# A change to a kernel

A Trainium2 kernel in Tile. Each change is traced through the code before it is run; then its result is given, and at the end why.

## The inputs

From the reference program:

~~~python
kernel_name = 'mk_cond_resid_d4_seqx_r2_0e01d8'
~~~

The reference program's inputs, by name, type and shape:

~~~text
x: float32 [128, 128, 512]
itok_B_0_7: int32 [128]
condB_deltat: float32 [128]
itok_B_0_63: int32 [128]
itok_B_0_8: int32 [128]
L0_cond_weight: float32 [8, 512, 512]
L0_cond_bias: float32 [8, 512]
L1_cond_amplitudes: float32 [64]
L1_cond_frequencies: float32 [64]
L2_cond_W: float32 [64, 512, 512]
L2_cond_b: float32 [64, 512]
L3_cond_W1: float32 [10, 512, 128]
L3_cond_b1: float32 [10, 128]
L3_cond_W2: float32 [10, 128, 512]
L3_cond_b2: float32 [10, 512]
L3_cond_gamma: float32 [10, 512]
L3_cond_beta: float32 [10, 512]
~~~

## The kernel

This version passes the check below.

~~~python
import math
from contextlib import ExitStack
import concourse.bass as bass
import concourse.tile as tile
from concourse import mybir
from concourse.bass import ds
from concourse.masks import make_identity
from concourse._compat import with_exitstack
F32 = mybir.dt.float32
F32R = mybir.dt.float32r
I32 = mybir.dt.int32
AF = mybir.ActivationFunctionType
ALU = mybir.AluOpType
ENG = mybir.EngineType
PSUM = bass.MemoryType.PSUM
P = 128
NB = 128
H = 512
C = 4
F = 64
LW = 2 * H + 1
NSUB = 8
NCAT = 64
NL = 10
LN_EPS = 1e-5
IN_RANGE = "the ids are clamped on the chip, and a slot is a rank among the samples"
@with_exitstack
def kernel_body(
    ctx: ExitStack,
    tc: tile.TileContext,
    xT: bass.AP,
    ids: bass.AP,
    times: bass.AP,
    w0: bass.AP,
    b0: bass.AP,
    w2: bass.AP,
    b2: bass.AP,
    lw_in: bass.AP,
    c2: bass.AP,
    gamma: bass.AP,
    beta: bass.AP,
    out: bass.AP,
):
    nc = tc.nc
    const = ctx.enter_context(tc.tile_pool(name="const", bufs=1))
    dram = ctx.enter_context(tc.tile_pool(name="dram", bufs=1, space=bass.MemoryType.DRAM))
    wraw = ctx.enter_context(tc.tile_pool(name="wraw", bufs=3))
    xin = ctx.enter_context(tc.tile_pool(name="xin", bufs=1))
    ident = const.tile([P, P], F32, name="ident")
    mhalf = const.tile([P, 1], F32, name="mhalf")
    m1T = const.tile([P, NB], F32, name="m1T")
    ccT = const.tile([P, NB, C], F32, name="ccT")
    slot = const.tile([5, NB], I32, name="slot")
    idk = const.tile([NB, 5], I32, name="idk")
    w0s = const.tile([P, NSUB * C * 2 * H], F32R, name="w0s")
    lw = const.tile([P, LW], F32, name="lw")
    gd = const.tile([P, 2, H], F32, name="gd")
    rows_d = dram.tile([NB, H], F32, name="rows_d")
    cs_d = dram.tile([NB, 3, F], F32, name="cs_d")
    gd_d = dram.tile([NL, 2, H], F32, name="gd_d")
    tops = (NB - 1, NSUB - 1, NCAT - 1, NL - 1, 1)
    def diag(w, k, eng=nc.gpsimd):
        blk = bass.AP(tensor=w.tensor, offset=w.offset + 2 * k * P, ap=[list(w.ap[0]), [H + P, 2], [1, P]])
        idn = bass.AP(tensor=ident.tensor, offset=ident.offset, ap=[list(ident.ap[0]), [0, 2], [1, P]])
        eng.tensor_tensor(blk, blk, idn, ALU.add)
    S = [dict() for _ in range(NB + 1)]
    def val_of(j, i, eng):
        return nc.values_load(
            slot[j : j + 1, i : i + 1],
            engines=[eng],
            min_val=0,
            max_val=tops[j],
            skip_runtime_bounds_check_because=IN_RANGE,
        )
    def load_x(i):
        S[i]["x"] = xin.tile([P, C, P], F32, name="x", bufs=2)
        b = val_of(0, i, ENG.SP)
        nc.sync.dma_start(out=S[i]["x"], in_=xT[ds(b, 1)].rearrange("o p c t -> p (o c) t"))
    def load_cs(i):
        S[i]["cs"] = xin.tile([P, 3, F], F32, name="cs", bufs=2)
        nc.sync.dma_start(out=S[i]["cs"], in_=cs_d[i : i + 1].to_broadcast([P, 3, F]))
    def load_w2(i, k):
        w = wraw.tile([P, 2, H], F32, name="w")
        if k == 0:
            S[i]["cat"] = val_of(2, i, ENG.SP)
        nc.sync.dma_start(out=w, in_=w2[ds(S[i]["cat"], 1), k].rearrange("o p c h -> p (o c) h"))
        S[i]["w", k] = w
    def load_row(i):
        S[i]["row"] = xin.tile([P, H], F32, name="row")
        nc.sync.dma_start(out=S[i]["row"], in_=rows_d[i : i + 1].to_broadcast([P, H]))
    def load_b0(i):
        S[i]["b0"] = xin.tile([P, H], F32, name="b0")
        b = val_of(1, i, ENG.SP)
        nc.sync.dma_start(out=S[i]["b0"], in_=b0[ds(b, 1)].to_broadcast([P, H]))
    def turn_sin(i):
        d = S[i]
        d["xs"] = xin.tile([P, C, P], F32, name="xs")
        sn = d["cs"][:, 1:3, :].rearrange("p t f -> p (t f)")
        nc.gpsimd.tensor_tensor(d["xs"], d["x"], bcast(sn, C), ALU.mult)
    def turn_cos(i):
        d = S[i]
        xv = d["x"].rearrange("p c (t f) -> p (c t) f", t=2)
        nc.gpsimd.tensor_tensor(xv, xv, bcast(d["cs"][:, 0, :], 2 * C), ALU.mult)
    def bcast(a, n):
        return bass.AP(tensor=a.tensor, offset=a.offset, ap=[list(a.ap[0]), [0, n], list(a.ap[-1])])
    def turn_sum(i):
        d = S[i]
        xs = d["xs"]
        swp = bass.AP(tensor=xs.tensor, offset=xs.offset + F, ap=[list(xs.ap[0]), [P, C], [-F, 2], [1, F]])
        xv = d["x"].rearrange("p c (t f) -> p c t f", t=2)
        nc.vector.tensor_tensor(xv, xv, swp, ALU.add)
    def xsplit_h(i):
        d = S[i]
        d["xth"] = xin.tile([P, C, P], F32R, name="xth")
        nc.scalar.copy(d["xth"], d["x"])
    def xsplit_l(i):
        d = S[i]
        d["xtl"] = xin.tile([P, C, P], F32R, name="xtl")
        nc.vector.tensor_tensor(d["xtl"], d["x"], d["xth"].bitcast(F32), ALU.subtract)
    lrow = [lw[0:NL, j * H : (j + 1) * H] for j in range(2)]
    NQ = 2 * NSUB
    RING = 7
    WARM, WARM_Q = 11, 11
    with tc.tile_pool(name="pro", bufs=1) as pro, tc.tile_pool(
        name="prop", bufs=1, space=PSUM
    ) as prop, tc.manual_schedule():
        raws = {}
        def ring():
            return pro.tile([P, 2, H], F32, name="w0raw", bufs=RING)
        def w0_load(q):
            raws[q] = ring()
            nc.sync.dma_start(out=raws[q], in_=w0[q // 2, q % 2])
        def w0_part(q):
            return w0s[:, ds(q * 4 * H, 4 * H)].rearrange("p (c t h) -> p c t h", c=2, t=2)
        def w0_high(q):
            diag(raws[q], q % 2, nc.gpsimd if 8 <= q < 13 else nc.vector)
            nc.scalar.copy(w0_part(q)[:, :, 0, :], raws[q])
        def w0_low(q):
            raw, dst = raws.pop(q), w0_part(q)
            eng = nc.gpsimd if q == 4 else nc.vector
            eng.tensor_tensor(dst[:, :, 1, :], raw, dst[:, :, 0, :].bitcast(F32), ALU.subtract)
        idt = pro.tile([NB, 3 + NB], I32, name="idt")
        nc.sync.dma_start(out=idt, in_=ids)
        daf = pro.tile([NB, 1 + 2 * F], F32, name="daf")
        nc.scalar.dma_start(out=daf, in_=times)
        dtc, amp, freq = daf[:, 0:1], daf[:, 1 : 1 + F], daf[:, 1 + F :]
        for q in range(RING):
            w0_load(q)
        iot = pro.tile([P, NB], F32, name="iot")
        nc.gpsimd.iota(iot, [[1, NB]], base=0, channel_multiplier=0, allow_small_or_imprecise_dtypes=True)
        val = pro.tile([NB, 5], F32, name="val")
        nc.gpsimd.iota(val[:, 0:1], [[0, 1]], base=0, channel_multiplier=1, allow_small_or_imprecise_dtypes=True)
        nc.gpsimd.memset(mhalf, -0.5)
        make_identity(nc, ident)
        dtb = pro.tile([NB, F], F32, name="dtb")
        nc.vector.tensor_scalar(dtb, iot[:, 0:F], 0.0, dtc, ALU.mult, ALU.add)
        pw = pro.tile([NB, F], F32, name="pw")
        nc.gpsimd.tensor_tensor(pw, amp, dtb, ALU.pow)
        krow = pro.tile([P, NB], F32, name="krow")
        nc.vector.tensor_scalar(krow, idt[:, 3:], 0, NL - 1, ALU.max, ALU.min)
        nc.vector.scalar_tensor_tensor(krow, krow, float(NB), iot, ALU.mult, ALU.add)
        for j in range(3):
            nc.vector.tensor_scalar(val[:, j + 1 : j + 2], idt[:, j : j + 1], 0, tops[j + 1], ALU.max, ALU.min)
        kcol = pro.tile([NB, 2], F32, name="kcol")
        nc.vector.tensor_scalar(kcol[:, 1:2], val[:, 3:4], float(NB), None, ALU.mult)
        nc.vector.tensor_tensor(kcol[:, 0:1], kcol[:, 1:2], val[:, 0:1], ALU.add)
        cnt = pro.tile([NB, 2], F32, name="cnt")
        for j in range(2):
            less = pro.tile([NB, NB], F32, name="less", bufs=2)
            nc.vector.tensor_scalar(less, krow, kcol[:, j : j + 1], None, ALU.is_lt)
            nc.vector.tensor_reduce(cnt[:, j : j + 1], less, mybir.AxisListType.X, ALU.add)
        hot = pro.tile([NB, NB], F32, name="hot")
        nc.vector.tensor_scalar(hot, iot, cnt[:, 0:1], None, ALU.is_equal)
        nc.vector.tensor_tensor(val[:, 4:5], cnt[:, 0:1], cnt[:, 1:2], ALU.is_equal)
        sp = prop.tile([5, NB], F32, name="sp")
        nc.tensor.matmul(sp, lhsT=val, rhs=hot, start=True, stop=True)
        cp = prop.tile([NB, 5], F32, name="cp")
        nc.tensor.matmul(cp, lhsT=hot, rhs=val, start=True, stop=True)
        ang = pro.tile([NB, F], F32, name="ang")
        kk = pro.tile([NB, F], F32, name="kk")
        red = pro.tile([NB, F], F32, name="red")
        nred = pro.tile([NB, 2, F], F32, name="nred")
        sn = pro.tile([NB, 2, F], F32, name="sn")
        t3 = pro.tile([NB, 3, F], F32, name="t3")
        m1 = pro.tile([NB, 2, F], F32, name="m1")
        csl = pro.tile([NB, 3 * F], F32, name="csl")
        def angles():
            nc.vector.tensor_scalar(ang, freq, dtc, None, ALU.mult)
            magic = 12582912.0
            nc.vector.tensor_scalar(kk, ang, 1.0 / (2.0 * math.pi), magic, ALU.mult, ALU.add)
            nc.vector.tensor_scalar(kk, kk, magic, None, ALU.subtract)
            nc.vector.scalar_tensor_tensor(red, kk, -6.28125, ang, ALU.mult, ALU.add)
            nc.vector.scalar_tensor_tensor(red, kk, -(2.0 * math.pi - 6.28125), red, ALU.mult, ALU.add)
            pim = 3.1415925
            nc.vector.tensor_scalar(red, red, pim, -pim, ALU.min, ALU.max)
            nc.vector.tensor_scalar(nred[:, 0, :], red, -1.0, None, ALU.mult)
            nc.vector.tensor_tensor(nred[:, 0, :], red, nred[:, 0, :], ALU.max)
            nc.vector.tensor_scalar(nred[:, 1, :], nred[:, 0, :], -1.0, math.pi / 2.0, ALU.mult, ALU.add)
        def tables():
            nc.vector.tensor_tensor(t3[:, 1, :], sn[:, 0, :], pw, ALU.mult)
            nc.vector.tensor_tensor(t3[:, 0, :], sn[:, 1, :], pw, ALU.mult)
            nc.vector.tensor_scalar(t3[:, 2, :], t3[:, 1, :], -1.0, None, ALU.mult)
            nc.vector.tensor_scalar(t3[:, 0, :], t3[:, 0, :], 1.0, None, ALU.add)
            nc.vector.tensor_tensor(m1[:, 0, :], t3[:, 0, :], t3[:, 1, :], ALU.subtract)
            nc.vector.tensor_tensor(m1[:, 1, :], t3[:, 0, :], t3[:, 1, :], ALU.add)
        def tables_by_slot():
            rt = prop.tile([P, 3 * F + NB], F32, name="rt")
            cst, mst = rt[:, 0 : 3 * F], rt[:, 3 * F :]
            nc.tensor.matmul(cst, lhsT=hot, rhs=t3.rearrange("p t f -> p (t f)"), start=True, stop=True)
            nc.tensor.matmul(mst, lhsT=m1.rearrange("p t f -> p (t f)"), rhs=hot, start=True, stop=True)
            nc.scalar.copy(csl, cst)
            nc.sync.dma_start(out=cs_d.rearrange("b t f -> b (t f)"), in_=csl)
            nc.scalar.copy(m1T, mst)
        def gather(j, src, k):
            nc.gpsimd.indirect_dma_start(
                gd[:, j, :], None, src, bass.IndirectOffsetOnAxis(ap=idk[:, k : k + 1], axis=0)
            )
        w0_high(0)
        w0_high(1)
        nc.vector.tensor_copy(slot, sp)
        nc.vector.tensor_copy(idk, cp)
        for q in range(NQ):
            if q < 12:
                w0_high(q + 2)
            w0_low(q)
            if q == 13:
                w0_high(14)
                w0_high(15)
            if q + RING < NQ:
                w0_load(q + RING)
            if q == 0:
                angles()
            if q == 2:
                nc.scalar.activation(sn[:, 0, :], red, AF.Sin)
                nc.scalar.activation(sn[:, 1, :], nred[:, 1, :], AF.Sin)
                for j, src in enumerate((beta, c2)):
                    nc.sync.dma_start(out=lrow[j], in_=src)
                nc.sync.dma_start(out=gd_d[:, 0, :], in_=gamma)
            if q == 3:
                tables()
            if q == 4:
                tables_by_slot()
                load_x(0)
                nc.gpsimd.tensor_tensor(lrow[0], lrow[0], lrow[1], ALU.subtract)
            if q == 6:
                load_cs(0)
                nc.sync.dma_start(out=gd_d[:, 1, :], in_=lrow[0])
                load_cs(1)
            if q == 8:
                load_x(1)
                load_w2(0, 0)
                load_b0(0)
                load_w2(0, 1)
            if q == 9:
                gather(0, b2, 2)
            if q == 10:
                gather(1, c2, 3)
                turn_sin(0)
                turn_cos(0)
                turn_sin(1)
                turn_cos(1)
                nc.gpsimd.tensor_tensor(gd[:, 0, :], gd[:, 0, :], gd[:, 1, :], ALU.add)
            if q == 13:
                turn_sum(0)
                xsplit_h(0)
        xsplit_l(0)
        warm = prop.tile([P, H], F32, name="warm")
        for n in range(WARM):
            nc.tensor.matmul(
                warm, lhsT=w0s[:, ds(WARM_Q * 4 * H, P)], rhs=w0s[:, ds(WARM_Q * 4 * H + H, H)], start=True, stop=True
            )
    def rows_out(i):
        nc.sync.dma_start(out=rows_d, in_=gd[:, 0, :])
    act = ctx.enter_context(tc.tile_pool(name="act", bufs=1))
    psum = ctx.enter_context(tc.tile_pool(name="psum", bufs=1, space=PSUM))
    def c2_columns(i):
        tp = psum.tile([P, C, P], F32, name="pt")
        for c in range(C):
            nc.tensor.transpose(tp[:, c, :], gd[:, 1, c * P : (c + 1) * P], ident)
        nc.scalar.mul(ccT.rearrange("p b c -> p c b"), tp, -1.0)
    def load_lw(i):
        d = S[i]
        d["lang"] = val_of(3, i, ENG.SP)
        d["chg"] = val_of(4, i, ENG.SP)
        nc.sync.dma_start(
            out=lw,
            in_=lw_in[ds(d["lang"], 1)].rearrange("o p h -> p (o h)"),
            cond=d["chg"] > 0,
            cond_hint=None if i == 0 else False,
        )
    def load_gd(i):
        d = S[i]
        nc.sync.dma_start(
            out=gd,
            in_=gd_d[ds(d["lang"], 1)].to_broadcast([P, 2, H]),
            cond=d["chg"] > 0,
            cond_hint=None if i == 0 else False,
        )
    def wsplit_h(i, c):
        d = S[i]
        d["wh", c] = act.tile([P, H], F32R, name="wh", bufs=6)
        nc.scalar.copy(d["wh", c], d["w", c // 2][:, c % 2, :])
    def wsplit_l(i, c):
        d = S[i]
        d["wl", c] = act.tile([P, H], F32R, name="wl", bufs=4)
        eng = nc.gpsimd if c == 3 else nc.vector
        eng.tensor_tensor(d["wl", c], d["w", c // 2][:, c % 2, :], d["wh", c].bitcast(F32), ALU.subtract)
    def l0_reg(i):
        S[i]["sub"] = val_of(1, i, ENG.PE)
    KINDS = (("xth", 0), ("xth", 1), ("xtl", 0))
    L0_ORDER = (
        [(*KINDS[k], c) for c in range(C) for k in range(2)] + [(*KINDS[2], c) for c in range(C)],
        [(*kind, c) for c in range(C) for kind in KINDS],
    )
    def l0(i, lo, hi):
        d = S[i]
        if lo == 0:
            d["p0"] = psum.tile([P, H], F32, name="p0")
        for n in range(lo, hi):
            xa, k, c = L0_ORDER[i > 0][n]
            off = (2 * c + k) * H
            nc.tensor.matmul(
                d["p0"],
                lhsT=d[xa][:, c, :],
                rhs=w0s[:, ds(d["sub"] * (C * 2 * H) + off, H)],
                start=(n == 0),
                stop=(n == 11),
            )
    def x2(i):
        d = S[i]
        d["x2"] = act.tile([P, H], F32, name="x2")
        nc.vector.scalar_tensor_tensor(d["x2"], d["b0"], m1T[:, i : i + 1], d["p0"], ALU.mult, ALU.add)
    def t2(i):
        d = S[i]
        d["pr"] = psum.tile([P, C, P], F32, name="pr")
        for c in range(C):
            nc.tensor.transpose(d["pr"][:, c, :], d["x2"][:, c * P : (c + 1) * P], ident)
    def x2_row(i):
        x2 = S[i]["x2"]
        nc.gpsimd.tensor_tensor(x2, x2, S[i]["row"], ALU.add)
    def x2_h(i):
        d = S[i]
        d["xh"] = act.tile([P, C, P], F32R, name="xh")
        nc.scalar.copy(d["xh"], d["pr"])
    def x2_l(i):
        d = S[i]
        d["xl"] = act.tile([P, C, P], F32R, name="xl")
        nc.vector.tensor_tensor(d["xl"], d["pr"], d["xh"].bitcast(F32), ALU.subtract)
    L2_ORDER = []
    for pair in (0, 1):
        for c in (2 * pair, 2 * pair + 1):
            L2_ORDER += [("xh", "wh", c), ("xh", "wl", c)]
        for c in (2 * pair, 2 * pair + 1):
            L2_ORDER += [("xl", "wh", c)]
    def l2(i):
        d = S[i]
        d["p2"] = psum.tile([P, H], F32, name="p2")
        for n, (xa, wa, c) in enumerate(L2_ORDER):
            nc.tensor.matmul(d["p2"], lhsT=d[xa][:, c, :], rhs=d[wa, c], start=(n == 0), stop=(n == 11))
    def usum(i):
        d = S[i]
        d["u"] = act.tile([P, H], F32, name="u", bufs=3)
        nc.vector.tensor_tensor(d["u"], d["p2"], d["x2"], ALU.add)
    def vrow_of(i):
        u = S[i]["u"]
        nc.gpsimd.tensor_tensor(u, u, gd[:, 1, :], ALU.add)
    def t3(i):
        d = S[i]
        d["pt"] = psum.tile([P, C, P], F32, name="pt")
        for c in range(C):
            nc.tensor.transpose(d["pt"][:, c, :], d["u"][:, c * P : (c + 1) * P], ident)
    def u_t(i):
        d = S[i]
        d["uT"] = act.tile([P, C, P + 1], F32, name="uT")
        nc.scalar.copy(d["uT"][:, :, 0:P], d["pt"])
        nc.gpsimd.tensor_copy(d["uT"][:, :, P], ccT[:, i, :])
    def h1(i):
        d = S[i]
        d["ph"] = psum.tile([P, P + 1], F32, name="ph")
        for c in range(C):
            nc.tensor.matmul(
                d["ph"], lhsT=lw[:, c * P : (c + 1) * P], rhs=d["uT"][:, c, :], start=(c == 0), stop=(c == C - 1)
            )
    def hbias(i):
        d = S[i]
        d["hb"] = act.tile([P, 1], F32, name="hb")
        nc.vector.tensor_tensor(d["hb"], d["ph"][:, P : P + 1], lw[:, 2 * H : 2 * H + 1], ALU.add)
    def relu(i):
        d = S[i]
        d["h"] = act.tile([P, P], F32, name="h")
        nc.scalar.activation(d["h"], d["ph"][:, 0:P], AF.Relu, bias=d["hb"])
    def h2(i):
        d = S[i]
        d["py"] = psum.tile([P, H], F32, name="py", bufs=2)
        nc.tensor.matmul(d["py"], lhsT=d["h"], rhs=lw[:, H : 2 * H], start=True, stop=True)
    def ysum(i):
        d = S[i]
        d["y"] = act.tile([P, H], F32, name="y")
        sm = act.tile([P, 1], F32, name="sm")
        nc.vector.scalar_tensor_tensor(d["y"], d["py"], 0.0, d["u"], ALU.add, ALU.add, accum_out=sm)
        d["nm"] = act.tile([P, 1], F32, name="nm")
        nc.vector.tensor_scalar(d["nm"], sm, -1.0 / H, None, ALU.mult)
    def square(i):
        d = S[i]
        d["vs"] = act.tile([P, 1], F32, name="vs")
        nc.scalar.activation(d["py"], d["y"], AF.Square, bias=d["nm"], accum_out=d["vs"])
    def rstd(i):
        d = S[i]
        va = act.tile([P, 1], F32, name="va")
        nc.gpsimd.tensor_scalar(va, d["vs"], 1.0 / H, LN_EPS, ALU.mult, ALU.add)
        d["rs"] = act.tile([P, 1], F32, name="rs")
        nc.gpsimd.tensor_tensor(d["rs"], va, mhalf, ALU.pow)
    def scaled(i):
        d = S[i]
        d["o"] = act.tile([P, H], F32, name="o" if i < NB - 1 else "x2")
        nc.vector.scalar_tensor_tensor(d["o"], d["y"], d["nm"], gd[:, 0, :], ALU.add, ALU.mult)
    def final(i):
        d = S[i]
        nc.vector.scalar_tensor_tensor(d["o"], d["o"], d["rs"], d["u"], ALU.mult, ALU.add)
    def store(i):
        b = val_of(0, i, ENG.SP)
        nc.sync.dma_start(out=out[ds(b, 1)].rearrange("o p h -> (o p) h"), in_=S[i]["o"])
    OPS = {
        "cs": (load_cs, 2), "x": (load_x, 2), "w2.0": (load_w2, 1, 0), "w2.1": (load_w2, 1, 1),
        "b0": (load_b0, 1), "row": (load_row, 0), "lw": (load_lw, -2), "gd": (load_gd, -2), "store": (store, -3),
        "sin0": (turn_sin, 1), "cos0": (turn_cos, 1), "sin": (turn_sin, 2), "cos": (turn_cos, 2), "sum": (turn_sum, 1), "xth": (xsplit_h, 1), "xtl": (xsplit_l, 0),
        "reg": (l0_reg, 1), "l0.a": (l0, 0, 0, 2), "l0.b": (l0, 0, 2, 12), "x2": (x2, 0),
        "t2": (t2, -1), "xh": (x2_h, -1), "xl": (x2_l, -1), "x2row": (x2_row, -1),
        "wh0": (wsplit_h, 0, 0), "wh1": (wsplit_h, 0, 1), "wh2": (wsplit_h, 0, 2), "wh3": (wsplit_h, 0, 3),
        "wl0": (wsplit_l, 0, 0), "wl1": (wsplit_l, 0, 1), "wl2": (wsplit_l, 0, 2), "wl3": (wsplit_l, -1, 3),
        "l2": (l2, -1), "u": (usum, -1), "t3": (t3, -1),
        "uT": (u_t, -2), "h1": (h1, -2), "hb": (hbias, -2), "relu": (relu, -2),
        "h2": (h2, -3), "y": (ysum, -3), "sq": (square, -3), "o": (scaled, -3), "v": (vrow_of, -3),
        "rs": (rstd, -3), "fin": (final, -3), "fin1": (final, -4), "store1": (store, -4), "ccT": (c2_columns, -1), "rows": (rows_out, 0),
    }
    STEP = (
        "t2 cs uT xtl x xh l0.a h2 lw xl wl3 w2.0 x2row row wh0 wh1 l2 y sq o v rs gd wh2 wl0 sum sin cos u wh3 "
        "fin store wl1 w2.1 l0.b xth x2 b0 h1 hb relu wl2 reg t3"
    )
    ORDER = {
        0: "l0.a l0.b wh0 wh1 wl0 wl1 w2.0 cs x rows row wh2 wh3 x2 sum wl2 w2.1 b0 xth reg",
        1: STEP.replace(" cs ", " ").replace("x2row", "sin0 cos0 cs x2row").replace(" l2", " l2 ccT").replace("sin cos ", ""),
        2: STEP.replace("row wh0", "row sin0 cos0 wh0"),
        NB: "t2 uT xh h2 lw xl wl3 x2row l2 y sq o v rs h1 u hb relu t3 gd fin store",
        NB + 1: "uT h2 lw h1 y hb relu sq o v rs gd",
        NB + 2: "h2 y fin1 store1 sq o v rs fin store",
    }
    with tc.manual_schedule():
        l0_reg(0)
        for a in range(NB + 3):
            for name in ORDER.get(a, STEP).split():
                f, k, *args = OPS[name]
                if 0 <= a + k < NB:
                    f(a + k, *args)
            if 3 <= a < NB:
                S[a - 3].clear()
def kernel(**inputs):
    import numpy as _np
    import concourse.bacc as _bacc
    import concourse.tile as _tile
    from concourse import mybir as _mybir
    from concourse.bass_utils import run_bass_kernel_spmd as _run
    def parts(a):
        n, k, m = a.shape
        return a.reshape(n, k // P, P, m).transpose(0, 2, 1, 3)
    def halves(a):
        n, k, m = a.shape
        return a.reshape(n, 2, 2, P, m).transpose(0, 1, 3, 2, 4)
    g = {k: _np.asarray(v) for k, v in inputs.items()}
    ids = [g[k] for k in ("itok_B_0_7", "itok_B_0_63", "itok_B_0_8")]
    by_sample = [g["L1_cond_amplitudes"], g["L1_cond_frequencies"]]
    even_first = g["x"].reshape(NB, F, 2, H).transpose(0, 3, 2, 1).reshape(NB, H, P)
    data = {
        "xT": parts(even_first),
        "ids": _np.concatenate([_np.stack(ids, axis=1), _np.broadcast_to(ids[2], (NB, NB))], axis=1),
        "times": _np.concatenate(
            [g["condB_deltat"][:, None]] + [_np.broadcast_to(a, (NB, F)) for a in by_sample], axis=1
        ),
        "w0": halves(g["L0_cond_weight"].transpose(0, 2, 1)),
        "b0": g["L0_cond_bias"],
        "w2": halves(g["L2_cond_W"]),
        "b2": g["L2_cond_b"],
        "lw_in": _np.concatenate(
            [parts(g["L3_cond_W1"]).reshape(NL, P, H), g["L3_cond_W2"], g["L3_cond_b1"][:, :, None]], axis=2
        ),
        "c2": g["L3_cond_b2"],
        "gamma": g["L3_cond_gamma"],
        "beta": g["L3_cond_beta"],
    }
    nc = _bacc.Bacc("TRN2", target_bir_lowering=False, num_devices=1)
    arrays, args = {}, []
    for name, a in data.items():
        a = _np.ascontiguousarray(a)
        arrays[f"in_{name}_dram"] = a
        args.append(
            nc.dram_tensor(f"in_{name}_dram", a.shape, _mybir.dt.from_np(a.dtype), kind="ExternalInput").ap()
        )
    args.append(nc.dram_tensor("out_0_dram", (NB, P, H), F32, kind="ExternalOutput").ap())
    with _tile.TileContext(nc) as tc:
        kernel_body(tc, *args)
    r = _run(nc, [arrays], core_ids=[0])
    return r.results[0]["out_0_dram"].reshape(NB, 2, F, H).transpose(0, 2, 1, 3).reshape(NB, P, H)
~~~

## The check

Each version is built for the chip and then run in the instruction-level simulator with its race detector on. The run must end, and the outputs must be finite and agree with the reference within bounds. A version can fail by a data race, a semaphore race, a deadlock, NaN or inf, wrong values, a read of memory that it has not written, or a refusal by the build. The simulator fills memory that was never written with NaN and refuses most reads of bytes that still belong to an earlier tile. Tile gives a tile its slot at its first write; tiles of one tag take their slots in the order in which the code first writes them, while other ready work may be reordered; a deadlock over slots is found when the kernel is built.

## Change 1, to the kernel above

~~~diff
--- before.py
+++ after.py
@@ -23,6 +23,7 @@
 NCAT = 64
 NL = 10
 LN_EPS = 1e-5
+SPLIT_AT = 13
 IN_RANGE = "the ids are clamped on the chip, and a slot is a rank among the samples"
 @with_exitstack
 def kernel_body(
@@ -54,10 +55,12 @@
     idk = const.tile([NB, 5], I32, name="idk")
     w0s = const.tile([P, NSUB * C * 2 * H], F32R, name="w0s")
     lw = const.tile([P, LW], F32, name="lw")
+    lr = const.tile([P, H], F32R, name="lr")
     gd = const.tile([P, 2, H], F32, name="gd")
     rows_d = dram.tile([NB, H], F32, name="rows_d")
     cs_d = dram.tile([NB, 3, F], F32, name="cs_d")
     gd_d = dram.tile([NL, 2, H], F32, name="gd_d")
+    lr_d = dram.tile([NL, P, H], F32, name="lr_d")
     tops = (NB - 1, NSUB - 1, NCAT - 1, NL - 1, 1)
     def diag(w, k, eng=nc.gpsimd):
         blk = bass.AP(tensor=w.tensor, offset=w.offset + 2 * k * P, ap=[list(w.ap[0]), [H + P, 2], [1, P]])
@@ -288,6 +291,21 @@
             cond=d["chg"] > 0,
             cond_hint=None if i == 0 else False,
         )
+    def lo_load(i):
+        nc.sync.dma_start(out=lr.bitcast(F32), in_=lw_in[i, :, 0:H])
+    def lo_make(i):
+        hi = psum.tile([P, H], F32R, name="hi")
+        nc.scalar.copy(hi, lr.bitcast(F32))
+        nc.vector.tensor_tensor(lr, lr.bitcast(F32), hi.bitcast(F32), ALU.subtract)
+    def lo_store(i):
+        nc.sync.dma_start(out=lr_d[i], in_=lr.bitcast(F32))
+    def load_lr(i):
+        d = S[i]
+        how = {} if i == SPLIT_AT else dict(cond=d["chg"] > 0, cond_hint=False)
+        nc.sync.dma_start(out=lr.bitcast(F32), in_=lr_d[ds(d["lang"], 1)].rearrange("o p h -> p (o h)"), **how)
+    def h2_round(i):
+        nc.scalar.copy(lw[:, 0:H].bitcast(F32R), lw[:, 0:H])
+        nc.scalar.copy(lr, lr.bitcast(F32))
     def load_gd(i):
         d = S[i]
         nc.sync.dma_start(
@@ -379,27 +397,39 @@
         d["ph"] = psum.tile([P, P + 1], F32, name="ph")
         for c in range(C):
             nc.tensor.matmul(
-                d["ph"], lhsT=lw[:, c * P : (c + 1) * P], rhs=d["uT"][:, c, :], start=(c == 0), stop=(c == C - 1)
+                d["ph"], lhsT=lw[:, H + c * P : H + (c + 1) * P], rhs=d["uT"][:, c, :], start=(c == 0), stop=(c == C - 1)
             )
     def hbias(i):
         d = S[i]
         d["hb"] = act.tile([P, 1], F32, name="hb")
-        nc.vector.tensor_tensor(d["hb"], d["ph"][:, P : P + 1], lw[:, 2 * H : 2 * H + 1], ALU.add)
+        nc.scalar.activation(d["hb"], d["ph"][:, P : P + 1], AF.Identity, bias=lw[:, 2 * H : 2 * H + 1])
     def relu(i):
         d = S[i]
         d["h"] = act.tile([P, P], F32, name="h")
         nc.scalar.activation(d["h"], d["ph"][:, 0:P], AF.Relu, bias=d["hb"])
+        if i >= SPLIT_AT:
+            d["hh"] = act.tile([P, P], F32R, name="hh")
+            nc.scalar.activation(d["hh"], d["ph"][:, 0:P], AF.Relu, bias=d["hb"])
+    def h_low(i):
+        d = S[i]
+        if i >= SPLIT_AT:
+            d["hl"] = act.tile([P, P], F32R, name="hl")
+            nc.vector.tensor_tensor(d["hl"], d["h"], d["hh"].bitcast(F32), ALU.subtract)
     def h2(i):
         d = S[i]
         d["py"] = psum.tile([P, H], F32, name="py", bufs=2)
-        nc.tensor.matmul(d["py"], lhsT=d["h"], rhs=lw[:, H : 2 * H], start=True, stop=True)
+        if i < SPLIT_AT:
+            nc.tensor.matmul(d["py"], lhsT=d["h"], rhs=lw[:, 0:H], start=True, stop=True)
+        else:
+            for n, (ha, k) in enumerate((("hh", 0), ("hh", 1), ("hl", 0))):
+                nc.tensor.matmul(d["py"], lhsT=d[ha], rhs=(lw[:, 0:H].bitcast(F32R), lr)[k], start=(n == 0), stop=(n == 2))
     def ysum(i):
         d = S[i]
         d["y"] = act.tile([P, H], F32, name="y")
         sm = act.tile([P, 1], F32, name="sm")
         nc.vector.scalar_tensor_tensor(d["y"], d["py"], 0.0, d["u"], ALU.add, ALU.add, accum_out=sm)
         d["nm"] = act.tile([P, 1], F32, name="nm")
-        nc.vector.tensor_scalar(d["nm"], sm, -1.0 / H, None, ALU.mult)
+        nc.scalar.mul(d["nm"], sm, -1.0 / H)
     def square(i):
         d = S[i]
         d["vs"] = act.tile([P, 1], F32, name="vs")
@@ -412,14 +442,13 @@
         nc.gpsimd.tensor_tensor(d["rs"], va, mhalf, ALU.pow)
     def scaled(i):
         d = S[i]
-        d["o"] = act.tile([P, H], F32, name="o" if i < NB - 1 else "x2")
-        nc.vector.scalar_tensor_tensor(d["o"], d["y"], d["nm"], gd[:, 0, :], ALU.add, ALU.mult)
+        nc.vector.scalar_tensor_tensor(d["y"], d["y"], d["nm"], gd[:, 0, :], ALU.add, ALU.mult)
     def final(i):
         d = S[i]
-        nc.vector.scalar_tensor_tensor(d["o"], d["o"], d["rs"], d["u"], ALU.mult, ALU.add)
+        nc.vector.scalar_tensor_tensor(d["u"], d["y"], d["rs"], d["u"], ALU.mult, ALU.add)
     def store(i):
         b = val_of(0, i, ENG.SP)
-        nc.sync.dma_start(out=out[ds(b, 1)].rearrange("o p h -> (o p) h"), in_=S[i]["o"])
+        nc.sync.dma_start(out=out[ds(b, 1)].rearrange("o p h -> (o p) h"), in_=S[i]["u"])
     OPS = {
         "cs": (load_cs, 2), "x": (load_x, 2), "w2.0": (load_w2, 1, 0), "w2.1": (load_w2, 1, 1),
         "b0": (load_b0, 1), "row": (load_row, 0), "lw": (load_lw, -2), "gd": (load_gd, -2), "store": (store, -3),
@@ -430,19 +459,20 @@
         "wl0": (wsplit_l, 0, 0), "wl1": (wsplit_l, 0, 1), "wl2": (wsplit_l, 0, 2), "wl3": (wsplit_l, -1, 3),
         "l2": (l2, -1), "u": (usum, -1), "t3": (t3, -1),
         "uT": (u_t, -2), "h1": (h1, -2), "hb": (hbias, -2), "relu": (relu, -2),
+        "lo.l": (lo_load, -1), "lo": (lo_make, -1), "lo.s": (lo_store, -1), "lr": (load_lr, -2), "hi": (h2_round, -2), "hl": (h_low, -2),
         "h2": (h2, -3), "y": (ysum, -3), "sq": (square, -3), "o": (scaled, -3), "v": (vrow_of, -3),
         "rs": (rstd, -3), "fin": (final, -3), "fin1": (final, -4), "store1": (store, -4), "ccT": (c2_columns, -1), "rows": (rows_out, 0),
     }
     STEP = (
-        "t2 cs uT xtl x xh l0.a h2 lw xl wl3 w2.0 x2row row wh0 wh1 l2 y sq o v rs gd wh2 wl0 sum sin cos u wh3 "
-        "fin store wl1 w2.1 l0.b xth x2 b0 h1 hb relu wl2 reg t3"
+        "t2 lo.l cs uT xtl x xh l0.a h2 lw lr xl wl3 w2.0 lo lo.s x2row row wh0 wh1 l2 y sq o v rs gd wh2 wl0 sum sin cos hi u wh3 "
+        "fin store wl1 w2.1 l0.b xth x2 b0 h1 hb relu hl wl2 reg t3"
     )
     ORDER = {
         0: "l0.a l0.b wh0 wh1 wl0 wl1 w2.0 cs x rows row wh2 wh3 x2 sum wl2 w2.1 b0 xth reg",
         1: STEP.replace(" cs ", " ").replace("x2row", "sin0 cos0 cs x2row").replace(" l2", " l2 ccT").replace("sin cos ", ""),
         2: STEP.replace("row wh0", "row sin0 cos0 wh0"),
-        NB: "t2 uT xh h2 lw xl wl3 x2row l2 y sq o v rs h1 u hb relu t3 gd fin store",
-        NB + 1: "uT h2 lw h1 y hb relu sq o v rs gd",
+        NB: "t2 uT xh h2 lw lr xl wl3 x2row l2 y sq o v rs h1 u hi hb relu hl t3 gd fin store",
+        NB + 1: "uT h2 lw lr h1 y hi hb relu hl sq o v rs gd",
         NB + 2: "h2 y fin1 store1 sq o v rs fin store",
     }
     with tc.manual_schedule():
@@ -450,6 +480,8 @@
         for a in range(NB + 3):
             for name in ORDER.get(a, STEP).split():
                 f, k, *args = OPS[name]
+                if name in ("lo.l","lo","lo.s") and a+k >= NL: continue
+                if name in ("lr", "hi") and a + k < SPLIT_AT: continue
                 if 0 <= a + k < NB:
                     f(a + k, *args)
             if 3 <= a < NB:
@@ -481,7 +513,7 @@
         "w2": halves(g["L2_cond_W"]),
         "b2": g["L2_cond_b"],
         "lw_in": _np.concatenate(
-            [parts(g["L3_cond_W1"]).reshape(NL, P, H), g["L3_cond_W2"], g["L3_cond_b1"][:, :, None]], axis=2
+            [g["L3_cond_W2"], parts(g["L3_cond_W1"]).reshape(NL, P, H), g["L3_cond_b1"][:, :, None]], axis=2
         ),
         "c2": g["L3_cond_b2"],
         "gamma": g["L3_cond_gamma"],
~~~

### Trace

1. The diff, hunk by hunk.
- `SPLIT_AT = 13`, a new constant.
- `lr`, a const F32R tile of 2 KiB per partition, and `lr_d`, a DRAM tile [10, 128, 512].
- `lo_load`, `lo_make`, `lo_store`, `load_lr`, `h2_round`: touch `lr`, `lr_d`, `lw[:, 0:H]` and a new PSUM tag "hi".
- `h1`, `h2`: the two weights swap halves of `lw`; `h2` has a three-matmul F32R path from sample 13.
- `hbias` and the `nm` scale move from Vector to Scalar.
- `relu`, `h_low`: new act tags "hh" and "hl".
- `scaled` writes into `d["y"]` and `final` into `d["u"]`; tag "o" and its "x2" alias go; `store` reads `u`.
- OPS, STEP and ORDER gain lo.l, lo, lo.s, lr, hi, hl, with skips in the driver loop.
- The host concatenation puts W2 before W1.

2. Does PSUM still fit? Before: pt, p0, pr, p2, ph at one bank each and py at two make 7. "hi" is 512 fp32, one bank, so 8 of 8. The `prop` pool closes before `psum` opens. It fits exactly.

3. Is there SBUF room? Bytes per partition:
- const: 131072 + 4100 + 4096 + 512 + 4 + 512 + 2048 + 512 + 20 = 142876, plus lr 2048 = 144924.
- wraw: 12288. xin: 4096 + 1536 + 5·2048 = 15872.
- act: wh 12288, wl 8192, x2, xh, xl 6144, u 6144, uT 2064, h 512, y 2048, hh and hl 1024, six small tiles 24: 38440.
- Sum 211524; rounding the small tiles to 32 bytes adds under 300.
The Trainium skill puts usable space near 208 KiB, 212992. It fits by about 1.2 KiB. In the prologue, `pro` is about 36.7 KB beside 173084, also below.

4. Are the new operands legal? `nc.scalar.copy(hi, lr.bitcast(F32))` writes 4-byte elements to PSUM from Scalar. The subtract in `lo_make` has one PSUM input. `hbias` on Scalar reads a PSUM column with a [P, 1] bias. Gpsimd gets no PSUM operand. Legal as printed.

5. Is every row of `lr_d` written before its read? lo.* has k = -1, so a = 1 handles row 0 and a = 10 handles row 9; a = 11 gives index 10 and is skipped. `load_lr(13)` is at a = 15 and is unconditional. All ten rows exist, and the reuse of `lr` between trips is ordered by tracked accesses.

6. Do rounded weights reach a sample that needs unrounded ones? At a = 15, STEP has "h2 lw lr ... hi": h2(12) reads plain F32 `lw[:, 0:H]`, then lw(13), lr(13), then hi(13) rounds. `h1` uses columns H to 2H, which hi never touches. For i > 13 both loads share `d["chg"] > 0`; without a change, rounding again leaves the values alone. At a = 129, h2(126) precedes lw(127), lr(127) and hi(127). The values stand: hh·W_hi + hh·W_lo + hl·W_hi.

7. Host layout: W2 now fills columns 0..511 and W1 columns 512..1023, matching `h1`, `h2` and `lo_load`; b1 stays at 2H.

8. Does the longer life of `u` outrun `bufs=3`? At middle trip a = 50, u(49) takes the slot of u(46), whose store was issued at a = 49. At a = 128, u(127) takes that of u(124), stored at a = 127. No later reader of the old tile remains.

9. Does the longer life of `y` outrun its single slot? `act` has `bufs=1`, and `act.tile([P, H], F32, name="y")` gives no override. The reader `d["y"]` in `final` is new; formerly it read `d["o"]`. Middle trip a = 50: y(47), sq(47), o(47), rs(47), fin(47) all in that trip, before y(48) at a = 51. At a = 128, "y sq o v rs ... fin" completes sample 125. Fine there.

10. The last trips. At a = 129, ORDER[NB + 1] is "uT h2 lw lr h1 y hi hb relu hl sq o v rs gd": y(126) takes the slot, o(126) rewrites it in place, and no fin appears. At a = 130, ORDER[NB + 2] is "h2 y fin1 store1 sq o v rs fin store". With k = -3, "y" is ysum(127), whose first write is `nc.vector.scalar_tensor_tensor(d["y"], d["py"], ...)`. With k = -4, "fin1" is final(126), which reads S[126]["y"].

11. What does ysum(127) need? The only "y" slot, still held by y(126) until its last accessor, final(126). That accessor is written after ysum(127), and both are on `nc.vector`. So ysum(127) waits for final(126), which stands behind it in the same Vector queue; the Trainium skill calls that queue strict FIFO. That is a cycle.

12. Could something break the cycle? S[126] is not cleared at a = 130, and `S[a - 3].clear()` would not remove an access anyway. Another engine cannot run final(126). The prologue's turn_sin(1) also claims the single "xs" slot before turn_sum(0) reads the old tile, but it is on gpsimd while turn_sum is on Vector, and turn_cos(0) is already ahead, so Vector proceeds; that is no cycle. Here claimant and reader share one queue. A free reorder of ready work could place final(126) first, but the whole loop stands under `with tc.manual_schedule():`, whose purpose is the written order; its internals are not printed. That is the one uncertainty.

13. Was this safe before? Yes: o(126) sat in tag "o", so y(126)'s last reader was scaled(126) at a = 129, ahead of ysum(127). Removing "o" while keeping "y fin1" makes the cycle.

14. Weighing: capacity, operand legality, DRAM coverage and rounding order show no fault. The single-slot "y" at the last trip does, on every run, and a slot deadlock is met when the kernel is built, before any simulated value. The forecast is a deadlock between ysum(127) and final(126).

Verdict before the run: it deadlocks (chance of passing: 9 in 100).

### Result

The version deadlocked.

~~~text
DeadlockException: Deadlock detected!
Tile y_18369 (needed by I-18371, InstTensorScalarPtr from kernel.py::430) is waiting for a slot of tag 'y' (without tag= or offset=, a tile's tag is its name) of pool 'act' (bufs=1); all of that tag's slots are held by y_18341.
If the tiles on a line above must be live at the same time, raise bufs= for their tag or give some of them another tag.
  line 531, in kernel: with _tile.TileContext(nc) as tc:
~~~

## Trying a fix

Step 11 found it: y_18369 is the "y" tile of ysum(127), and y_18341, which holds the one slot of pool 'act', is that of ysum(126), still wanted by final(126). The repair is to write fin1 ahead of y; a second slot is unnecessary.

~~~diff
--- before.py
+++ after.py
@@ -474,5 +474,5 @@
         NB: "t2 uT xh h2 lw lr xl wl3 x2row l2 y sq o v rs h1 u hi hb relu hl t3 gd fin store",
         NB + 1: "uT h2 lw lr h1 y hi hb relu hl sq o v rs gd",
-        NB + 2: "h2 y fin1 store1 sq o v rs fin store",
+        NB + 2: "h2 fin1 store1 y sq o v rs fin store",
     }
     with tc.manual_schedule():
~~~

With fin1 first, final(126) needs only y(126), rs(126) and u(126), all ready by the end of trip 129, so the "y" slot is free before ysum(127). In every other trip fin already precedes the next y. No space is added. rs(127) still follows final(126), and py has two slots. What remains is a fault that the build stop hid, such as a race or a value outside bounds on the new split path; steps 2 to 8 argue against it. Chance of passing: 85 in 100.

The patched version was refused by the build.

~~~text
DOES NOT COMPILE: [INTERNAL_ERROR] [NCC_INLA001] Unhandled exception with message: === BIR verification failed ===
Reason: Instruction output is consumed by FP32r matmult I-2397 but is not rounded to FP32r
Instruction: I-182
Opcode: DMACopy
Instruction Source: (DMACopy: I-182)Source Kernel "kernel:"File "kernel.py",line 240
Output index: 0
Argument AP:
Access Pattern: [[1025,10],[1,512]]
Offset: 0
Memory Location: {lw_73}@SB<0,151232>(128x4100)#Internal DebugInfo: <lw_73||[128, 1025]>
[cut]
~~~

### A second try, on top of the first

The deadlock is gone; the first try fell short of a second fault that it hid. The build says that I-182, a DMACopy writing 10 rows by 512 of lw_73 from line 240, feeds FP32r matmul I-2397 unrounded. That is the `lrow` load of beta. `h2` reads `lw[:, 0:H].bitcast(F32R)`, and `h2_round` rounds in place, yet the refusal names a write made long before; likely any unrounded write to the tile counts. `load_lw` then has the same slip, and so has `lr`, which `lo_load` and `load_lr` fill by DMA. The message is cut. The repair needs F32R tiles written by rounding instructions alone: a tile "lh", and `lr` as W2 minus it, making the DRAM table needless. "lh" needs 2048 bytes; moving "y" into the bank of "hi" frees them.

~~~diff
--- before.py
+++ after.py
@@ -61,5 +61,4 @@
     cs_d = dram.tile([NB, 3, F], F32, name="cs_d")
     gd_d = dram.tile([NL, 2, H], F32, name="gd_d")
-    lr_d = dram.tile([NL, P, H], F32, name="lr_d")
     tops = (NB - 1, NSUB - 1, NCAT - 1, NL - 1, 1)
     def diag(w, k, eng=nc.gpsimd):
@@ -292,19 +291,9 @@
             cond_hint=None if i == 0 else False,
         )
-    def lo_load(i):
-        nc.sync.dma_start(out=lr.bitcast(F32), in_=lw_in[i, :, 0:H])
-    def lo_make(i):
-        hi = psum.tile([P, H], F32R, name="hi")
-        nc.scalar.copy(hi, lr.bitcast(F32))
-        nc.vector.tensor_tensor(lr, lr.bitcast(F32), hi.bitcast(F32), ALU.subtract)
-    def lo_store(i):
-        nc.sync.dma_start(out=lr_d[i], in_=lr.bitcast(F32))
-    def load_lr(i):
-        d = S[i]
-        how = {} if i == SPLIT_AT else dict(cond=d["chg"] > 0, cond_hint=False)
-        nc.sync.dma_start(out=lr.bitcast(F32), in_=lr_d[ds(d["lang"], 1)].rearrange("o p h -> p (o h)"), **how)
     def h2_round(i):
-        nc.scalar.copy(lw[:, 0:H].bitcast(F32R), lw[:, 0:H])
-        nc.scalar.copy(lr, lr.bitcast(F32))
+        d = S[i]
+        d["lh"] = act.tile([P, H], F32R, name="lh")
+        nc.scalar.copy(d["lh"], lw[:, 0:H])
+        nc.vector.tensor_tensor(lr, lw[:, 0:H], d["lh"].bitcast(F32), ALU.subtract)
     def load_gd(i):
         d = S[i]
@@ -423,8 +412,8 @@
         else:
             for n, (ha, k) in enumerate((("hh", 0), ("hh", 1), ("hl", 0))):
-                nc.tensor.matmul(d["py"], lhsT=d[ha], rhs=(lw[:, 0:H].bitcast(F32R), lr)[k], start=(n == 0), stop=(n == 2))
+                nc.tensor.matmul(d["py"], lhsT=d[ha], rhs=(d["lh"], lr)[k], start=(n == 0), stop=(n == 2))
     def ysum(i):
         d = S[i]
-        d["y"] = act.tile([P, H], F32, name="y")
+        d["y"] = psum.tile([P, H], F32, name="y")
         sm = act.tile([P, 1], F32, name="sm")
         nc.vector.scalar_tensor_tensor(d["y"], d["py"], 0.0, d["u"], ALU.add, ALU.add, accum_out=sm)
@@ -460,10 +449,10 @@
         "l2": (l2, -1), "u": (usum, -1), "t3": (t3, -1),
         "uT": (u_t, -2), "h1": (h1, -2), "hb": (hbias, -2), "relu": (relu, -2),
-        "lo.l": (lo_load, -1), "lo": (lo_make, -1), "lo.s": (lo_store, -1), "lr": (load_lr, -2), "hi": (h2_round, -2), "hl": (h_low, -2),
+        "hi": (h2_round, -2), "hl": (h_low, -2),
         "h2": (h2, -3), "y": (ysum, -3), "sq": (square, -3), "o": (scaled, -3), "v": (vrow_of, -3),
         "rs": (rstd, -3), "fin": (final, -3), "fin1": (final, -4), "store1": (store, -4), "ccT": (c2_columns, -1), "rows": (rows_out, 0),
     }
     STEP = (
-        "t2 lo.l cs uT xtl x xh l0.a h2 lw lr xl wl3 w2.0 lo lo.s x2row row wh0 wh1 l2 y sq o v rs gd wh2 wl0 sum sin cos hi u wh3 "
+        "t2 cs uT xtl x xh l0.a h2 lw xl wl3 w2.0 x2row row wh0 wh1 l2 y sq o v rs gd wh2 wl0 sum sin cos hi u wh3 "
         "fin store wl1 w2.1 l0.b xth x2 b0 h1 hb relu hl wl2 reg t3"
     )
@@ -472,6 +461,6 @@
         1: STEP.replace(" cs ", " ").replace("x2row", "sin0 cos0 cs x2row").replace(" l2", " l2 ccT").replace("sin cos ", ""),
         2: STEP.replace("row wh0", "row sin0 cos0 wh0"),
-        NB: "t2 uT xh h2 lw lr xl wl3 x2row l2 y sq o v rs h1 u hi hb relu hl t3 gd fin store",
-        NB + 1: "uT h2 lw lr h1 y hi hb relu hl sq o v rs gd",
+        NB: "t2 uT xh h2 lw xl wl3 x2row l2 y sq o v rs h1 u hi hb relu hl t3 gd fin store",
+        NB + 1: "uT h2 lw h1 y hi hb relu hl sq o v rs gd",
         NB + 2: "h2 fin1 store1 y sq o v rs fin store",
     }
@@ -481,6 +470,5 @@
             for name in ORDER.get(a, STEP).split():
                 f, k, *args = OPS[name]
-                if name in ("lo.l","lo","lo.s") and a+k >= NL: continue
-                if name in ("lr", "hi") and a + k < SPLIT_AT: continue
+                if name == "hi" and a + k < SPLIT_AT: continue
                 if 0 <= a + k < NB:
                     f(a + k, *args)
~~~

Each F32R operand is now written only by a Scalar or Vector instruction with an F32R output, as "xth" and "xtl" are. "lh" replaces the 2048 bytes of "y", and "y" replaces "hi", so PSUM stays at 8 banks. Only Vector and Scalar touch "y", with one PSUM tensor input per Vector instruction. Within each trip h2 precedes hi, so "lh" frees in time. The remaining risk is another build rule or a fault that only the simulator shows. Chance of passing: 84 in 100.

The patched version passed the check.

The run confirms the patch, which was not run on a chip: it cures both faults, giving up the `lr_d` table. That any unrounded write to the tile counts stays a guess; "y" in PSUM was not tested alone. One claim is false. F32R operands are not "written only by a Scalar or Vector instruction": `wsplit_l` uses `nc.gpsimd` for c = 3.

## Why change 1 failed

The first fault was the slot cycle. The rule that a tag's tiles share `bufs` slots comes from the build's message, and the order of claimant and last reader from the code. Before the change, tag "o" took the value out of "y" at a = 129, so the same "y fin1" order was safe.

The second fault lay behind it. By the second message, output that an FP32r matmul consumes has to be rounded to FP32r by the instruction that writes it; viewing an F32 tile through `bitcast(F32R)` does not round it. The code adds that `h2_round` writes the whole of `lw[:, 0:H]` rounded before the split product first reads it. The build still held the prologue's load against that product, so the later rounding in place did not clear the earlier write. Before the change `h2` read `lw` as plain F32, and the F32R operands were tiles of their own, filled by F32R outputs.

On a chip. The build stops while the instructions are being ordered, so no program exists and nothing reaches a chip.

The trace in hindsight. The forecast of a deadlock was right, and steps 10 and 11 decided it; step 13 names what protected the earlier kernel. Step 12 left `tc.manual_schedule()` open; the result settles that no reorder rescued the pair.

Step 4 is false in "Legal as printed", and step 14 repeats it: the list in step 4 leaves out the F32R view of `lw`, which the build refused once the cycle was gone. Step 6 argued the values of that in-place rounding, a form that was never simulated; the patched version confirms the three-matmul sum with separate tiles, and the host layout of step 7. The first try passed the ordering and met the verifier with `lw` already at an address, so no lack of space, steps 2 and 3, stopped it.

To carry over. When a change makes a tile live longer, compare its new last reader with the first write that takes its slot (with `bufs=1`, that of the next tile in its tag), in every hand-written order, the drain trips at the end included. When a change feeds an F32R matmul, list all the writers of its operand tiles, those of the prologue and those through a bitcast view included, and check that each rounds to FP32r.
